# A change to a kernel

A Trainium2 kernel in raw Bass. Each change is traced through the code before it is run; then its result is given, and at the end why.

## The inputs

The reference program's inputs, by name, type and shape:

~~~text
L0_attn_x: float32 [8, 512, 128]
L0_attn_norm_w: float32 [128]
L0_attn_in_proj_w: float32 [772, 128]
L0_attn_conv_w: float32 [256, 1, 4]
L0_attn_conv_b: float32 [256]
L0_attn_A_log: float32 [4]
L0_attn_D: float32 [4]
L0_attn_dt_bias: float32 [4]
L0_attn_out_proj_w: float32 [128, 256]
L0_ffn_Wg: float32 [8, 128]
L0_ffn_W1: float32 [8, 512, 128]
L0_ffn_b1: float32 [8, 512]
L0_ffn_Wo: float32 [128, 256]
L0_ffn_bo: float32 [128]
L1_attn_ln_w: float32 [128]
L1_attn_ln_b: float32 [128]
L1_attn_Wh: float32 [128, 512]
L1_attn_bh: float32 [512]
L1_attn_Wqk: float32 [128, 128]
L1_attn_bqk: float32 [128]
L1_attn_qk_w: float32 [4, 128]
L1_attn_qk_b: float32 [4, 128]
L1_attn_rel_table: float32 [32]
L1_attn_Wout: float32 [256, 128]
L1_attn_bout: float32 [128]
L1_ffn_w_gate: int32 [384, 128]
L1_ffn_w_up: int32 [384, 128]
L1_ffn_w_down: int32 [128, 384]
~~~

## The kernel

This version passes the check below. Parts that the changes do not touch are left out, as marked.

~~~python
import concourse.bass as bass
from concourse import mybir
from contextlib import ExitStack
ALU = mybir.AluOpType
ACT = mybir.ActivationFunctionType
AX = mybir.AxisListType
F32 = mybir.dt.float32
F32R = mybir.dt.float32r
BF16 = mybir.dt.bfloat16
I32 = mybir.dt.int32
U32 = mybir.dt.uint32
P = 128
SEQS, TOK = 8, 512
CH = TOK // P
NT = SEQS * CH
HEADS, HD = 4, 64
INNER = HEADS * HD
EXPERTS, HID = 8, 256
GROUP = 32
FFN = 384
LN_EPS, RMS_EPS, TOP_EPS = 1e-5, 1e-6, 1e-9
# ... lines 22 to 25 left out
GTILES = tuple(2 * n // P + EXPERTS - 1 for n in GCAP)
# ... lines 27 to 37 left out
def build(nc, x_in, vectors, rows, in_wT, W1T, b1, squares, W4, b4, Wff, out):
    ctx = ExitStack()
    with ctx:
        def sb(name, shape, dt=F32):
            return ctx.enter_context(nc.sbuf_tensor(name, shape, dt))
        def sem(name):
            return ctx.enter_context(nc.semaphore(name))
        X = sb("X", [P, SEQS, CH, P])
        RES = sb("RES", [P, SEQS, CH, P])
# ... lines 47 to 49 left out
        def bank(b):
            return ps[:, b, :]
        ident = sb("ident", [P, P])
        identb = sb("identb", [P, P], BF16)
        zero = sb("zero", [P, P])
# ... lines 55 to 68 stand in the diff
        w_in_hi = sb("w_in_hi", [P, 772], F32R)
        w_in_lo = sb("w_in_lo", [P, 772], F32R)
        w_dt = sb("w_dt", [P, 2, HEADS], F32R)
        w1 = RES[:].rearrange("p s c d -> p s (c d)")
        w1_hi = sb("w1_hi", [P, EXPERTS, 512], F32R)
        w1_lo = sb("w1_lo", [P, EXPERTS, 512], F32R)
        columns = sb("columns", [P, 23])
        normw, convb, dskip, lnw, lnb = (columns[:, a:b] for a, b in ((0, 1), (9, 11), (11, 13), (13, 14), (14, 15)))
        convw = columns[:, 1:9].rearrange("p (h k) -> p h k", h=2)
        qkw, qkb = columns[:, 15:19], columns[:, 19:23]
        shared = sb("shared", [P, 296])
        alog, dtb, table = shared[:, 0:4], shared[:, 4:8], shared[0:GROUP, 8:40]
# ... lines 81 to 84 left out
        wg = w4[:, 640:648]
        w4s = sb("w4s", [P, 640])
# ... lines 87 to 94 left out
        Zr = [sb(f"Z{k}", [P, CH, P]) for k in range(4)]
        Z = Zr[0]
        add = sb("add", [P, CH, P])
        z_cols, near, before = w_in[:, 0:TOK], w_in[:, TOK:TOK + P], w_in[:, TOK + P:TOK + 2 * P]
        stats_t = sb("stats_t", [P, CH, 6])
# ... lines 100 to 106 stand in the diff
        x_shift = sb("x_shift", [P, SEQS, CH])
        x_rstd = sb("x_rstd", [P, SEQS, CH])
# ... lines 109 to 115 left out
        pickb = sb("pickb", [P, CH, EXPERTS], BF16)
# ... lines 117 to 123 stand in the diff
        weight = sb("weight", [P, SEQS, CH])
# ... lines 125 to 127 left out
        tile_expert = sb("tile_expert", [1, 2, 48], I32)
        tile_rows = sb("tile_rows", [1, 2, 48], I32)
        z1 = sb("z1", [P, CH, P])
# ... lines 131 to 137 stand in the diff
        g_rows = [nc.dram_tensor(f"g_rows{g}", [GTILES[g] * P, HID], F32, kind="Internal").ap() for g in range(2)]
        early = ExitStack()
        def sb(name, shape, dt=F32):
            return early.enter_context(nc.sbuf_tensor(name, shape, dt))
        XT_hi = sb("XT_hi", [P, SEQS, TOK], F32R)
        XT_lo = sb("XT_lo", [P, SEQS, TOK], F32R)
        NC = NT * HEADS
        dt_t, ecum_t, etail_t, dec_t = (sb(n, [P, SEQS, CH, HEADS]) for n in ("dt_t", "ecum_t", "etail_t", "dec_t"))
        expA = sb("expA", [P, HEADS])
        parts = sb("parts", [P, NT, P], BF16)
# ... lines 148 to 150 left out
        b1r = work[0:1]
# ... lines 152 to 154 left out
        lnb_avg = gz[1][:, 0, 0:P]
# ... lines 156 to 161 left out
        b4r = state[0:1, 0:640]
# ... lines 163 to 176 stand in the diff
        ZT_hi = [sb(f"ZT_hi{k}", [P, TOK], F32R) for k in range(2)]
# ... lines 178 to 199 left out
        x_loaded, w1_loaded, weights_loaded, rel_written, rel_loaded = (
            sem(n) for n in ("x_loaded", "w1_loaded", "weights_loaded", "rel_written", "rel_loaded"))
        consts, fillers = sem("consts"), sem("fillers")
        set_v, set_t, set_a, set_g = sem("set_v"), sem("set_t"), sem("set_a"), sem("set_g")
        parts_written, rows_moved, out_stored = sem("parts_written"), sem("rows_moved"), sem("out_stored")
# ... lines 205 to 215 stand in the diff
                             "wlo_made", "resD_made"))
        xs_made, ladd_made, x_final = sem("xs_made"), sem("ladd_made"), sem("x_final")
        taps_made, conv2_made = sem("A_taps"), sem("A_conv2")
        early_loaded, resA_made = sem("early_loaded"), sem("resA_made")
        proj_made, tap_made, conv_made, bc_made, th_made, xc_made, tz_made, gz_made = (
            sem("A_" + n) for n in ("proj", "tap", "conv", "bc", "th", "xc", "tz", "gz"))
        G_made, T_made, D_made, E_made, M_made, dtx_made, btok_made, wdtx_made = (
            sem("A_" + n) for n in ("G", "T", "D", "E", "M", "dtx", "btok", "wdtx"))
# ... lines 224 to 231 left out
        zvar_made, zpow_made, rvar_made, rpow_made, ln_step = (
            sem(n) for n in ("zvar", "zpow", "rvar", "rpow", "ln_step"))
# ... lines 234 to 246 left out
        NEARLY, NLOADS = 4, 4
# ... lines 248 to 276 left out
        def gseqs(g):
# ... lines 278 to 283 stand in the diff
            else:
# ... lines 285 to 287 left out
        SCATTER_AT = {14: ((0, 0),), 15: ((0, 1),), 16: ((0, 2),), 18: ((0, 3), (1, 0)), 19: ((1, 1),), 20: ((1, 2),),
                      22: ((1, 3), (2, 0)), 23: ((2, 1),), 24: ((2, 2),), 26: ((2, 3), (3, 0)), 27: ((3, 1),),
                      28: ((3, 2), (3, 3)), 30: ((4, 0),), 31: ((4, 1),), 32: ((4, 2), (4, 3)),
                      34: ((5, 0), (5, 1)), 35: ((5, 2), (5, 3)), 38: ((6, 0), (6, 1)), 39: ((6, 2), (6, 3)),
# ... lines 292 to 297 stand in the diff
        MOE_AT = (14, 16, 18, 20, 22, 24, 26, 28, 30, 32, 33, 34)
        @block.sync
        def _(sp):
            def x_pair(j):
                sp.dma_start(X[:].rearrange("p (j two) c d -> p j (two c) d", two=2)[:, j],
                             x_pairs[j].rearrange("(c p) d -> p c d", p=P)).then_inc(x_loaded, 16)
            def w1_pair(j):
                sp.dma_start(w1.rearrange("p (j two) n -> p j two n", two=2)[:, j],
                             w1_pairs[j].rearrange("e p n -> p e n")).then_inc(w1_loaded, 16)
# ... lines 307 to 322 left out
            for dst, src in ((out_weights[:], squares.rearrange("k p n -> p k n")), (w4[:], W4), (b4r[:], b4),
                             (wffn_i, Wff)):
                sp.dma_start(dst, src).then_inc(weights_loaded, 16)
            next_w1(2)
# ... lines 327 to 337 stand in the diff
            sp.wait_ge(fillers, 1)
            for g in range(P // GROUP):
                sp.dma_start(near[GROUP * g:GROUP * (g + 1), GROUP * g:GROUP * (g + 1)],
# ... lines 341 to 379 left out
            for i in range(0, SEQS):
                sp.wait_ge(x_final, i + 1)
                sp.dma_start(out[i].rearrange("(c p) d -> p c d", p=P), X[:, i]).then_inc(out_stored, 16)
            sp.wait_ge(out_stored, 16 * SEQS)
# ... lines 384 to 390 stand in the diff
            pool.memset(zero[:], 0.0).then_inc(set_g, 1)
# ... lines 392 to 419 stand in the diff
                pool.wait_ge(zvar_made, n - SEQS + 1)
                pool.wait_ge(z_made, n * CH)
                pool.tensor_tensor(rstds[:, 0:k], vars_t[:, 0:k], mhalf[:, 0:k], ALU.pow).then_inc(zpow_made, 1)
            def res_power(stage, i):
                pool.wait_ge(rvar_made, RES_AT[stage, i] + 1)
                pool.tensor_tensor(rtemp[:, 0] if stage == 2 else res_rstd[:, i], rvar[:], mhalf[:, 0], ALU.pow)\
# ... lines 426 to 446 left out
            def gate(step, place):
# ... lines 448 to 452 left out
# ... lines 453 to 464 stand in the diff
                    .then_inc(consts, 1)
            pool.memset(counts[:], 0.0).then_inc(consts, 1)
            pool.memset(onesb[:], 1.0).then_inc(consts, 1)
            pool.memset(upto[:], 1.0).then_inc(consts, 1)
            pool.wait_ge(consts, 11)
            pool.affine_select(out=upto[:], in_=upto[:], compare_op=ALU.is_ge, fill=0.0, base=0,
                               pattern=[[1, EXPERTS], [-1, EXPERTS]], channel_multiplier=0).then_inc(consts, 1)
            pool.affine_select(out=earlier[:], in_=onesb[:], compare_op=ALU.is_ge, fill=0.0, base=-1,
                               pattern=[[1, P]], channel_multiplier=-1).then_inc(consts, 1)
# ... lines 474 to 490 stand in the diff
# ... lines 491 to 493 left out
            def decayedA(i, c):
                pool.wait_ge(dtx_made, i * CH + c + 1)
                pool.wait_ge(S_made, i * 3 + c)
                pool.tensor_tensor(wdtx[:].rearrange("p (h d) -> p h d", h=HEADS),
# ... lines 498 to 595 left out
        def _(act):
# ... lines 597 to 601 left out
            def z(stage, i, tiles=range(CH)):
                n = stage * SEQS + i
                if tiles[0] == 0:
                    act.wait_ge(scale_made, n + 1)
# ... lines 606 to 610 left out
                    elif stage == 2 and i < 2:
                        act.wait_ge(z_cols_T, SEQS)
# ... lines 613 to 623 stand in the diff
            def gate(step, place):
                for i, at in gate_at(step):
                    if place == 0 and at in (5, 6):
                        z(1, i, range(2 * at - 10, 2 * at - 8))
                    if place == 0 and at == 7:
                        act.wait_ge(z_cols_T, i + 1)
                        act.wait_ge(logits_made, i)
                        act.activation(z_cols, bank(7), ACT.Copy).then_inc(z_cols_made, 1)
            act.wait_ge(early_loaded, 16 * NEARLY)
            act.activation(expA[:], alog[:], ACT.Exp).then_inc(expA_made, 1)
            act.wait_ge(set_v, 1)
# ... lines 635 to 661 stand in the diff
                act.activation(u[:, half], bank(half), ACT.Identity, bias=convb[:, half:half + 1],
                               scale=convw[:, half, 3:4]).then_inc(tap_made, 1)
                if half == 1:
                    act.wait_ge(conv2_made, i * 3)
                    for k in range(1, 4):
                        act.activation(taps[k - 1], bank(1), ACT.Identity,
                                       scale=convw[:, 1, 3 - k:4 - k]).then_inc(taps_made, 1)
# ... lines 669 to 680 stand in the diff
# ... lines 681 to 867 left out
        def _(dve):
            steps_ln = [0]
            def ln_op(ins):
                steps_ln[0] += 1
                ins.then_inc(ln_step, 1)
            def stats(stage, i):
                bn_stats(stage, i)
                bn_aggr(stage, i)
            def scales(stage, i):
                n = stage * SEQS + i
                dve.wait_ge(zpow_made, n - SEQS + 1)
                dve.wait_ge(z_made, n * CH)
                k = 1 if stage == 2 else 0
                if stage == 3:
                    dve.scalar_tensor_tensor(shift[:], mv[:, :, 0], -1.0, rstds[:, k], ALU.mult, ALU.mult)\
                       .then_inc(scale_made, 1)
                else:
                    ln_op(dve.scalar_tensor_tensor(prod[:], mv[:, :, 0], -1.0, rstds[:, k], ALU.mult, ALU.mult))
                    dve.wait_ge(ln_step, steps_ln[0])
                    dve.tensor_scalar(shift[:], prod[:], 1.0, None, ALU.add).then_inc(scale_made, 1)
                if stage == 2:
                    dve.tensor_copy(x_rstd[:, i], rstds[:, 0]).then_inc(xs_made, 1)
                    dve.scalar_tensor_tensor(x_shift[:, i], mv[:, :, 0], -1.0, rstds[:, 0], ALU.mult, ALU.mult)\
                       .then_inc(xs_made, 1)
            def bn_stats(stage, i):
                n = stage * SEQS + i
                dve.wait_ge(mv_made, n * CH)
                if stage > 0:
                    dve.wait_ge(x_new, n - SEQS + 1)
                for c in range(CH):
                    dve.bn_stats(stats_t[:, c], X[:, i, c]).then_inc(stats_made, 1)
            def bn_aggr(stage, i):
                n = stage * SEQS + i
                dve.wait_ge(stats_made, (n + 1) * CH)
                dve.wait_ge(scale_made, n)
                for c in range(CH):
                    dve.bn_aggr(mv[:, c], stats_t[:, c]).then_inc(mv_made, 1)
                if stage > 0:
                    dve.wait_ge(mv_made, (n + 1) * CH)
                    dve.wait_ge(zpow_made, n - SEQS)
                    ins = dve.tensor_scalar(vars_t[:, 0], mv[:, :, 1], LN_EPS, None, ALU.add)
                    if stage == 2:
                        ins = dve.tensor_scalar(vars_t[:, 1], mv[:, :, 1], 1.0 + LN_EPS, LN_EPS * LN_EPS, ALU.mult, ALU.add)
                    ins.then_inc(zvar_made, 1)
# ... lines 912 to 932 left out
            def lo(stage, i, dst, src):
                dve.wait_ge(hi_made, HI_AT[stage] + i + 1)
                dve.tensor_tensor(dst, bank(5), src.bitcast(F32), ALU.subtract).then_inc(lo_made, 1)
# ... lines 936 to 1083 left out
            def gate(step, place):
                for i, at in gate_at(step):
# ... lines 1086 to 1099 left out
                        x_add(1, i)
# ... lines 1101 to 1137 stand in the diff
                dve.tensor_scalar(shifted[:, 0:16], table[:, 0:16], root, None, ALU.mult).then_inc(shifted_made, 1)
                for k in sorted(set(BUCKETS[16:])):
                    first, many = BUCKETS.index(k), BUCKETS.count(k)
# ... lines 1141 to 1176 stand in the diff
                else:
                    dve.wait_ge(conv_made, i * 3 + k - 1)
# ... lines 1179 to 1206 stand in the diff
                return a.rearrange("p (h d) -> p h d", h=HEADS)
            def byhead(a, i, c):
                return a[:, i, c, :].unsqueeze(2).to_broadcast([P, HEADS, HD])
# ... lines 1210 to 1285 left out
                    stepA(i, c, par, first, last)
            convA(0, 3)
            xcA(0, 0, 0)
            xcA(0, 0, 1)
            add_biases()
            gzA(0, 0, 0)
            gzA(0, 0, 1)
            chunk_in(0, 0)
            decayed(0, 0)
            dve.wait_ge(consts, 13)
# ... lines 1296 to 1481 left out
        def _(pe):
# ... lines 1483 to 1487 left out
            def keep_busy(many, b):
                for k in range(many):
                    pe.matmul(bank(b).rearrange("p (k n) -> p k n", k=4), identb[:],
                              identb[:].unsqueeze(1).to_broadcast([P, 4, P]), start=True, stop=True)
# ... lines 1492 to 1499 left out
            def gate(step, place):
                for i, at in gate_at(step):
# ... lines 1502 to 1537 left out
                    if place == 0 and at == 7:
                        pe.wait_ge(z_made, (SEQS + i + 1) * CH)
                        pe.wait_ge(st_made, 3 * min(step // CH + 1, SEQS))
                        pe.wait_ge(z_cols_made, i)
                        for c in range(CH):
                            ins = pe.transpose(bank(7)[:, cols(c)], Zr[i % 4][:, c], ident[:])
                        ins.then_inc(z_cols_T, 1)
            def zt(par, c=None):
                part = slice(0, TOK) if c is None else cols(c)
# ... lines 1547 to 1582 stand in the diff
                        (bc_made, i * 2 + 1), (bc_made, i * 2 + 2)][k]
                if not (k < 2 and isinstance(i, int) and i == 0):
                    pe.wait_ge(*used)
                col = PROJ[k]
                split3(bank(k % 2), (w_in_hi[:, col:col + P], w_in_lo[:, col:col + P]),
                       (XT_hi[:, i, :], XT_lo[:, i, :])).then_inc(proj_made, 1)
            def chunk_in(i, c, par):
                t = i * CH + c
# ... lines 1591 to 1596 stand in the diff
# ... lines 1597 to 1600 left out
                pe.matmul(bank(4), identb[:], far4[:].rearrange("p h i -> p (h i)"), start=True, stop=False)
                pe.matmul(bank(4), parts[:, t, :], headrows_neg[:].rearrange("p h i -> p (h i)"), start=False, stop=False)
# ... lines 1603 to 1621 left out
# ... lines 1622 to 1627 stand in the diff
# ... lines 1628 to 1662 left out
# ... lines 1663 to 1689 stand in the diff
# ... lines 1690 to 1946 left out
~~~

## The check

Each version is built for the chip and then run in the instruction-level simulator with its race detector on. The run must end, and the outputs must be finite and agree with the reference within bounds. A version can fail by a data race, a semaphore race, a deadlock, NaN or inf, wrong values, a read of memory that it has not written, or a refusal by the build. The simulator fills memory that was never written with NaN and refuses most reads of bytes that still belong to an earlier tile. The race detector takes semaphore waits and drains, with what follows from them, as order. Queue order serves between TensorE's matmuls and transposes, except in the row-tile case below; on another engine it does not order a compute instruction's write after an earlier compute instruction's read, whatever the distance. It also counts as data races, when nothing orders them, two engines on one PSUM bank and 32-partition quadrant, reads included; two matmuls from different row tiles of one tiling mode into one bank and quadrant; and two Pool instructions in which different Q7 cores both read or both write the same 16 partitions, the cores being counted from each operand's start partition. A wait on an engine's compute instruction covers its earlier compute instructions. Most reads of SBUF or PSUM bytes last written under another tensor's name are refused, padding included.

## Change 1, to the kernel above

~~~diff
--- before.py
+++ after.py
@@ -55,14 +55,14 @@
         onesb = sb("onesb", [P, P], BF16)
         earlier = sb("earlier", [P, P], BF16)
         squares4 = sb("squares4", [P, 4, P])
-        negavg, avgrow, cumneg, allneg = squares4[:, 0], squares4[0:1, 1], squares4[:, 2], squares4[:, 3]
+        centre, avgrow, cumneg, allneg = squares4[:, 0], squares4[0:1, 1], squares4[:, 2], squares4[:, 3]
         lg, top = (squares4[:, 2 * k:2 * k + 2].rearrange("p a (s c e) -> p (a s) c e", s=SEQS // 2, c=CH) for k in range(2))
         far4 = sb("far4", [P, HEADS, P], BF16)
         mhalf = sb("mhalf", [P, 2, CH])
         iota8 = sb("iota8", [P, EXPERTS])
-        tilei = sb("tilei", [P, 64], I32)
+        rowpick = sb("rowpick", [P, 2, CH, EXPERTS])
+        tilei = rowpick[:].rearrange("p k c e -> p (k c e)").bitcast(I32)
         tilef = sb("tilef", [P, 64])
-        iota8i = tilei[:, 0:EXPERTS]
         regions = sb("regions", [P, 2, EXPERTS])
         upto = sb("upto", [P, EXPERTS, EXPERTS])
         w_in = sb("w_in", [P, 772])
@@ -100,7 +100,9 @@
         mv = sb("mv", [P, CH, 2])
         vars_t = sb("vars_t", [P, 2, CH])
         rstds = sb("rstds", [P, 2, CH])
-        negmean = sb("negmean", [P, CH])
+        lndiff = sb("lndiff", [P, 1])
+        rstds0 = sb("rstds0", [P, 2, 2, CH])
+        shift0 = sb("shift0", [P, 2, CH])
         prod = sb("prod", [P, CH])
         shift = sb("shift", [P, CH])
         credit = sb("credit", [1, 5])
@@ -117,7 +119,6 @@
         seqcount = sb("seqcount", [P, EXPERTS])
         counts = sb("counts", [P, SEQS + 1, EXPERTS], BF16)
         rowbase = sb("rowbase", [P, CH, EXPERTS])
-        rowpick = sb("rowpick", [P, 2, CH, EXPERTS])
         dest = sb("dest", [P, SEQS, 2, CH], U32)
         back = sb("back", [P, SEQS, 2, CH], U32)
         second = sb("second", [P, SEQS, CH])
@@ -131,7 +132,6 @@
         rstats_t = sb("rstats_t", [P, CH, 6])
         rmv = sb("rmv", [P, CH, 2])
         rvar = sb("rvar", [P, CH])
-        rnegmean = sb("rnegmean", [P, CH])
         scratch = nc.dram_tensor("rel_scratch", [GROUP * 65], F32, kind="Internal").ap()
         parts_scratch = nc.dram_tensor("parts_scratch", [P * 3 * P], BF16, kind="Internal").ap()
         z_rows = [nc.dram_tensor(f"z_rows{g}", [GROWS[g], P], F32, kind="Internal").ap() for g in range(2)]
@@ -163,14 +163,17 @@
         tails = sb("tails", [P, 8, P])
         ytok = tails[:, 0:4].rearrange("p (k c) d -> p k (c d)", k=2)
         yf = tails[:, 4:8].rearrange("p (k c) d -> p k c d", k=2)
-        sm = tails
+        HALF = NC // 2
+        sm = [tails[:, :, 0:HALF], Zr[3][:].rearrange("p c d -> p (c d)").rearrange("p (k n) -> p k n", k=8)]
         assert NC == P
         dtx = sb("dtx", [P, 2, INNER])
         wdtx = sb("wdtx", [P, INNER])
-        cparts = wdtx[:, 0:3 * NC // 2].bitcast(BF16).rearrange("p (q n) -> p q n", q=3)
+        spare = Zr[2][:].rearrange("p c d -> p (c d)")
+        cparts = [a.bitcast(BF16).rearrange("p (q n) -> p q n", q=3) for a in (wdtx[:, 0:3 * HALF // 2], spare[:, 0:3 * HALF // 2])]
         Edec = sb("Edec", [P, 2, HEADS, P])
         Mdec = Edec
-        cpartsT = Edec[:, 0].rearrange("p h i -> p (h i)")[:, 0:3 * P // 2].bitcast(BF16).rearrange("p (q n) -> p q n", q=3)
+        cpartsT = [a[0:HALF, 0:3 * P // 2].bitcast(BF16).rearrange("p (q n) -> p q n", q=3)
+                   for a in (Edec[:, 0].rearrange("p h i -> p (h i)"), spare[:, P:])]
         early.close()
         def sb(name, shape, dt=F32):
             return ctx.enter_context(nc.sbuf_tensor(name, shape, dt))
@@ -205,11 +208,11 @@
         x_new, stats_made, mv_made, scale_made, z_made = (
             sem(n) for n in ("x_new", "stats_made", "mv_made", "scale_made", "z_made"))
         zT_made, hi_made, lo_made = sem("zT_made"), sem("hi_made"), sem("lo_made")
-        pool_step = sem("pool_step")
+        zvar0_made, zpow0_made, cumexp_made = (sem(n) for n in ("zvar0_made", "zpow0_made", "cumexp_made"))
         resB_made, resB_tile, resC_made, rstats_made, rmv_made = (
             sem(n) for n in ("resB_made", "resB_tile", "resC_made", "rstats_made", "rmv_made"))
-        fold_made, folded, w1hi_made, w1lo_made, dt_made = (
-            sem(n) for n in ("fold_made", "folded", "w1hi_made", "w1lo_made", "dt_made"))
+        fold_made, w1hi_made, w1lo_made, dt_made = (
+            sem(n) for n in ("fold_made", "w1hi_made", "w1lo_made", "dt_made"))
         step_v, step_a = sem("step_v"), sem("step_a")
         expA_made, cum_in_psum, cum_copied, parts_made, partsT_in_psum, shifted_made, wlo_made, resD_made = (
             sem(n) for n in ("expA_made", "cum_in_psum", "cum_copied", "parts_made", "partsT_in_psum", "shifted_made",
@@ -278,6 +281,8 @@
             return slice(g * SPLIT, SPLIT + g * (SEQS - SPLIT))
         def gate_at(step):
             return [(i, step - CH * (i + 1)) for i in range(SEQS)]
+        def partsT_bank(b):
+            return (bank(6)[0:HALF, 0:3 * P // 2], bank(2)[0:HALF, P:P + 3 * P // 2])[b].bitcast(BF16)
         def resB_done(engine, i):
             if i < 3:
                 engine.wait_ge(resB_tile, (i + 1) * CH)
@@ -292,6 +297,7 @@
                       42: ((7, 0), (7, 1)), 43: ((7, 2), (7, 3))}
         GATE_END = CH * SEQS + 13
         H_BANKS = (0, 1, 3, 5)
+        CUM_BANKS = (4, 2)
         MOE_BANKS = (2, 7)
         GATE_BANKS, UP_BANKS = (0, 4, 3), (1, 2, 6)
         EARLY_D = 2
@@ -327,11 +333,14 @@
             next_x(3)
             next_w1(3)
             sp.wait_ge(fillers, 1)
-            sp.wait_ge(parts_made, 6)
-            sp.dma_start(parts_scratch.rearrange("(p q n) -> p q n", q=3, n=P), cpartsT).then_inc(parts_written, 16)
-            sp.wait_ge(parts_written, 16)
-            sp.dma_start(parts[0:3 * HEADS, :, :], parts_scratch.rearrange("(t r n) -> r t n", r=3 * HEADS, n=P))\
-              .then_inc(rows_moved, 16)
+            for b in range(2):
+                half = slice(b * HALF * 3 * P, (b + 1) * HALF * 3 * P)
+                sp.wait_ge(parts_made, 6 * b + 6)
+                sp.dma_start(parts_scratch[half].rearrange("(p q n) -> p q n", q=3, n=P), cpartsT[b])\
+                  .then_inc(parts_written, 16)
+                sp.wait_ge(parts_written, 16 * b + 16)
+                sp.dma_start(parts[0:3 * HEADS, b * NT // 2:(b + 1) * NT // 2, :],
+                             parts_scratch[half].rearrange("(t r n) -> r t n", r=3 * HEADS, n=P)).then_inc(rows_moved, 16)
             sp.wait_ge(shifted_made, 2 + len(set(BUCKETS[16:])))
             sp.dma_start(scratch.rearrange("(p n) -> p n", n=65), shifted[:]).then_inc(rel_written, 16)
             sp.wait_ge(rel_written, 16)
@@ -384,7 +393,7 @@
         @block.gpsimd
         def _(pool):
             pool.memset(ident[:], 0.0).then_inc(set_g, 1)
-            pool.memset(negavg, -1.0 / P).then_inc(set_g, 1)
+            pool.memset(centre, -1.0 / P).then_inc(set_g, 1)
             pool.memset(avgrow, 1.0 / P).then_inc(set_g, 1)
             pool.memset(mhalf[:], -0.5).then_inc(set_g, 1)
             pool.memset(allneg, -1.0).then_inc(set_g, 1)
@@ -392,28 +401,20 @@
             pool.wait_ge(set_g, 6)
             pool.affine_select(out=ident[:], in_=ident[:], compare_op=ALU.not_equal, fill=1.0, base=0,
                                pattern=[[-1, P]], channel_multiplier=1).then_inc(consts, 1)
+            pool.affine_select(out=centre, in_=centre, compare_op=ALU.not_equal, fill=1.0 - 1.0 / P, base=0,
+                               pattern=[[-1, P]], channel_multiplier=1).then_inc(set_g, 1)
             pool.affine_select(out=cumneg, in_=allneg, compare_op=ALU.is_ge, fill=0.0, base=0,
                                pattern=[[1, P]], channel_multiplier=-1).then_inc(consts, 1)
-            pool.iota(tilei[:], pattern=[[1, 64]], base=0, channel_multiplier=0).then_inc(consts, 1)
+            pool.iota(tilei, pattern=[[1, 64]], base=0, channel_multiplier=0).then_inc(consts, 1)
             pool.wait_ge(consts, 3)
-            pool.tensor_copy(tilef[:], tilei[:]).then_inc(consts, 1)
+            pool.tensor_copy(tilef[:], tilei).then_inc(consts, 1)
             pool.tensor_copy(identb[:], ident[:]).then_inc(consts, 1)
-            def scales(i, done):
-                pool.wait_ge(mv_made, (i + 1) * CH)
-                pool.wait_ge(scale_made, i)
-                pool.wait_ge(xs_made, i)
-                m, v = mv[:, :, 0], mv[:, :, 1]
-                pool.tensor_scalar(negmean[:], m, -1.0, None, ALU.mult).then_inc(pool_step, 1)
-                pool.tensor_scalar(vars_t[:, 0], v, LN_EPS, None, ALU.add).then_inc(pool_step, 1)
-                pool.tensor_scalar(vars_t[:, 1], v, 1.0 + RMS_EPS, LN_EPS * RMS_EPS, ALU.mult, ALU.add)\
-                    .then_inc(pool_step, 1)
-                pool.wait_ge(pool_step, done + 3)
-                pool.wait_ge(z_made, i * CH)
-                pool.tensor_tensor(rstds[:], vars_t[:], mhalf[:], ALU.pow).then_inc(pool_step, 1)
-                pool.wait_ge(pool_step, done + 4)
-                pool.tensor_tensor(shift[:], negmean[:], rstds[:, 1], ALU.mult).then_inc(scale_made, 1)
-                pool.tensor_copy(x_rstd[:, i, :], rstds[:, 0]).then_inc(xs_made, 1)
-                return done + 4
+            def power0(i):
+                pool.wait_ge(zvar0_made, i + 1)
+                if i > 1:
+                    pool.wait_ge(xs_made, i - 1)
+                    pool.wait_ge(z_made, (i - 1) * CH)
+                pool.tensor_tensor(rstds0[:, i % 2], vars_t[:], mhalf[:], ALU.pow).then_inc(zpow0_made, 1)
             def power(stage, i):
                 n = stage * SEQS + i
                 k = 2 if stage == 2 else 1
@@ -453,12 +454,12 @@
                 if place == 1:
                     for i, c in SCATTER_AT.get(step, ()):
                         scatter(i, c)
-            done = scales(0, 0)
+            power0(0)
             pool.wait_ge(set_a, 2)
             pool.tensor_tensor(w_dt[:, 1], w_in[:, 768:772], w_dt[:, 0].bitcast(F32), ALU.subtract).then_inc(wlo_made, 1)
             pool.tensor_tensor(w_in_lo[:], w_in[:], w_in_hi[:].bitcast(F32), ALU.subtract).then_inc(wlo_made, 1)
             for i in range(1, SEQS):
-                done = scales(i, done)
+                power0(i)
             pool.tensor_copy(iota8[:], tilef[:, 0:EXPERTS]).then_inc(consts, 1)
             for g in range(2):
                 pool.tensor_scalar(regions[:, g], tilef[:, 0:EXPERTS], float(GCAP[g]), None, ALU.mult)\
@@ -474,17 +475,17 @@
             pool.memset(parts[:].bitcast(F32), 0.0).then_inc(set_g, 1)
             pool.memset(headrows[:], 1.0).then_inc(set_g, 1)
             pool.memset(far4[:], 0.0).then_inc(set_g, 1)
-            pool.wait_ge(set_g, 9)
+            pool.wait_ge(set_g, 10)
             pool.affine_select(out=headrows[:], in_=headrows[:], compare_op=ALU.is_ge, fill=0.0, base=0,
                                pattern=[[-3, HEADS], [0, P]], channel_multiplier=1).then_inc(set_g, 1)
             pool.affine_select(out=far4[:], in_=far4[:], compare_op=ALU.is_ge, fill=FAR, base=0,
                                pattern=[[0, HEADS], [1, P]], channel_multiplier=-1).then_inc(set_g, 1)
-            pool.wait_ge(set_g, 11)
+            pool.wait_ge(set_g, 12)
             pool.affine_select(out=headrows[:], in_=headrows[:], compare_op=ALU.is_ge, fill=0.0, base=2,
                                pattern=[[3, HEADS], [0, P]], channel_multiplier=-1).then_inc(set_g, 1)
-            pool.wait_ge(set_g, 12)
+            pool.wait_ge(set_g, 13)
             pool.tensor_scalar(headrows_neg[:], headrows[:], -1.0, None, ALU.mult).then_inc(set_g, 1)
-            pool.wait_ge(set_g, 13)
+            pool.wait_ge(set_g, 14)
             pool.memset(near, FAR).then_inc(fillers, 1)
             pool.memset(before, 1.0 / GROUP).then_inc(fillers, 1)
             pool.wait_ge(fillers, 2)
@@ -613,11 +614,15 @@
                         act.wait_ge(scattered[i], 2 * CH * 16 * 2)
                     else:
                         act.wait_ge(zT_made, HI_AT[stage] + (i - 1 if stage == 2 else i))
+                if stage == 1 and i == 2:
+                    act.wait_ge(parts_written, 32)
+                if stage == 1 and i == 3:
+                    act.wait_ge(parts_made, 12)
                 dst = Zr[z_ring(stage, i)]
-                k = 1 if stage in (0, 2) else 0
+                rstd, bias = (rstds0[:, i % 2, 1], shift0[:, i % 2]) if stage == 0 else (rstds[:, 1 if stage == 2 else 0], shift[:])
                 for c in tiles:
-                    act.activation(dst[:, c], X[:, i, c], ACT.Identity, bias=shift[:, c:c + 1],
-                                   scale=rstds[:, k, c:c + 1]).then_inc(z_made, 1)
+                    act.activation(dst[:, c], X[:, i, c], ACT.Identity, bias=bias[:, c:c + 1],
+                                   scale=rstd[:, c:c + 1]).then_inc(z_made, 1)
             def input_z(i, c, made):
                 act.activation(z1[:, c], X[:, i, c], ACT.Identity, bias=x_shift[:, i, c:c + 1],
                                scale=x_rstd[:, i, c:c + 1]).then_inc(made, 1)
@@ -635,27 +640,33 @@
             act.activation(w_in_hi[:], w_in[:], ACT.Copy).then_inc(set_a, 1)
             act.activation(w_dt[:, 0], w_in[:, 768:772], ACT.Copy).then_inc(set_a, 1)
             def w1_part(i):
-                act.wait_ge(folded, i + 1)
-                act.activation(w1_hi[:, i, :], w1[:, i, :], ACT.Copy).then_inc(w1hi_made, 1)
-            def stage0(i, par, first=False, last=False):
-                if not first:
+                act.wait_ge(fold_made, i + 1)
+                act.activation(w1_hi[:, i, :], bank(i % 2), ACT.Copy).then_inc(w1hi_made, 1)
+            def dt_exp(b):
+                act.wait_ge(step_v, 17 * b + 2)
+                act.activation(sm[b][:, 1], sm[b][:, 0], ACT.Abs).then_inc(step_a, 1)
+                act.wait_ge(step_a, 2 * b + 1)
+                act.activation(sm[b][:, 2], sm[b][:, 1], ACT.Exp, scale=-1.0).then_inc(step_a, 1)
+            def cum_exp(b):
+                part = slice(b * SEQS // 2, (b + 1) * SEQS // 2)
+                act.wait_ge(cum_copied, 2 * b + 2)
+                for dst, src in ((ecum_t, sm[b][:, 3]), (etail_t, sm[b][:, 4]), (dec_t, bank(CUM_BANKS[b])[:, HALF:2 * HALF])):
+                    act.activation(dst[:, part].rearrange("p s c h -> p (s c h)"), src, ACT.Exp).then_inc(cumexp_made, 1)
+            def stage0(i):
+                if i > 1:
                     act.wait_ge(dt_made, i - 1)
                 hi(0, i, XT_hi[:, i, :])
-                if not last:
+                if i + 1 < SEQS:
                     z(0, i + 1)
+                if i == 4:
+                    dt_exp(0)
+                if i == 6:
+                    cum_exp(0)
                 w1_part(i)
             z(0, 0)
-            for par in range(2):
-                stage0(par, par, first=True)
-            for i in range(2, SEQS - 3, 2):
-                stage0(i, 0)
-                stage0(i + 1, 1)
-            stage0(SEQS - 2, 0)
-            stage0(SEQS - 1, 1, last=True)
-            act.wait_ge(step_v, 2)
-            act.activation(sm[:, 1], sm[:, 0], ACT.Abs).then_inc(step_a, 1)
-            act.wait_ge(step_a, 1)
-            act.activation(sm[:, 2], sm[:, 1], ACT.Exp, scale=-1.0).then_inc(step_a, 1)
+            for i in range(SEQS):
+                stage0(i)
+            dt_exp(1)
             def tapA(i, half):
                 act.wait_ge(proj_made, i * 6 + half + 1)
                 act.wait_ge(xc_made, i * 2)
@@ -669,12 +680,7 @@
             act.wait_ge(set_v, 3)
             for half in range(2):
                 tapA(0, half)
-            def small(a):
-                return a[:].rearrange("p s c h -> p (s c h)")
-            act.wait_ge(cum_copied, 2)
-            act.activation(small(ecum_t), sm[:, 3], ACT.Exp).then_inc(step_a, 1)
-            act.activation(small(etail_t), sm[:, 4], ACT.Exp).then_inc(step_a, 1)
-            act.activation(small(dec_t), bank(4)[:, 0:NC], ACT.Exp).then_inc(step_a, 1)
+            cum_exp(1)
             def tanhA(i, half, par, free):
                 act.wait_ge((conv_made, conv2_made)[half], i * 3 + 3)
                 if free is not None:
@@ -1101,37 +1107,78 @@
                     if place == 2 and at == 3:
                         stats(1, i)
             dve.memset(credit[:, 1:2], 0.0).then_inc(hf_made, DCREDIT)
-            dve.wait_ge(x_loaded, 16)
-            stats(0, 0)
-            dve.wait_ge(early_loaded, 16 * NEARLY)
-            dve.tensor_scalar(w_in[:], w_in[:], normw[:], None, ALU.mult).then_inc(set_v, 1)
-            stats(0, 1)
+            def vars0(i):
+                bn_aggr(0, i)
+                dve.wait_ge(mv_made, (i + 1) * CH)
+                dve.wait_ge(zpow0_made, i)
+                dve.tensor_scalar(vars_t[:, 0], mv[:, :, 1], LN_EPS, None, ALU.add)
+                dve.tensor_scalar(vars_t[:, 1], mv[:, :, 1], 1.0 + RMS_EPS, LN_EPS * RMS_EPS, ALU.mult, ALU.add)\
+                   .then_inc(zvar0_made, 1)
+            def scales0(i):
+                dve.wait_ge(zpow0_made, i + 1)
+                if i > 1:
+                    dve.wait_ge(z_made, (i - 1) * CH)
+                dve.scalar_tensor_tensor(shift0[:, i % 2], mv[:, :, 0], -1.0, rstds0[:, i % 2, 1], ALU.mult, ALU.mult)\
+                   .then_inc(scale_made, 1)
+                dve.tensor_copy(x_rstd[:, i], rstds0[:, i % 2, 0]).then_inc(xs_made, 1)
             def w1lo(i):
                 dve.wait_ge(w1hi_made, i + 1)
-                dve.tensor_tensor(w1_lo[:, i, :], w1[:, i, :], w1_hi[:, i, :].bitcast(F32), ALU.subtract)\
-                   .then_inc(w1lo_made, 1)
-            def stage0(i, par, first=False, last=False):
-                if not last:
-                    if par == 0:
-                        dve.wait_ge(x_loaded, (i + 4) * 8)
-                    stats(0, i + 2)
-                lo(0, i, XT_lo[:, i, :], XT_hi[:, i, :])
-                if not first:
-                    w1lo(i - 1)
-                dve.wait_ge(fold_made, i + 1)
-                dve.tensor_tensor(w1[:, i, :], w1[:, i, :], bank(par), ALU.add).then_inc(folded, 1)
-            stage0(0, 0, first=True)
-            stage0(1, 1)
-            for i in range(2, SEQS - 3, 2):
-                stage0(i, 0)
-                stage0(i + 1, 1)
-            dve.tensor_scalar(convw[:], convw[:], 0.5, None, ALU.mult).then_inc(set_v, 1)
-            dve.tensor_scalar(convb[:], convb[:], 0.5, None, ALU.mult).then_inc(set_v, 1)
+                dve.tensor_tensor(w1_lo[:, i, :], bank(i % 2), w1_hi[:, i, :].bitcast(F32), ALU.subtract).then_inc(w1lo_made, 1)
+            cb = lambda a: a.unsqueeze(1).to_broadcast([P, NT // 2, HEADS])
+            th3 = lambda a: a.rearrange("p (t h) -> p t h", h=HEADS)
+            steps = [0]
+            def step(ins):
+                steps[0] += 1
+                ins.then_inc(step_v, 1)
+                dve.wait_ge(step_v, steps[0])
+            def dt_in(b):
+                dve.wait_ge(dt_made, (b + 1) * SEQS // 2)
+                raw = bank(2 + b)[:, 0:2 * HALF].rearrange("p (t k h) -> p t k h", k=2, h=HEADS)
+                step(dve.tensor_tensor(th3(sm[b][:, 0]), raw[:, :, 0], cb(dtb[:]), ALU.add))
+                step(dve.tensor_tensor(th3(sm[b][:, 0]), th3(sm[b][:, 0]), raw[:, :, 1], ALU.add))
+            def dt_steps(b):
+                m = sm[b]
+                dt = dt_t[:, b * SEQS // 2:(b + 1) * SEQS // 2].rearrange("p s c h -> p (s c h)")
+                dve.wait_ge(step_a, 2 * b + 2)
+                step(dve.tensor_scalar(m[:, 5], m[:, 2], 2.0, None, ALU.add))
+                step(dve.reciprocal(m[:, 6], m[:, 5]))
+                step(dve.tensor_tensor(m[:, 7], m[:, 2], m[:, 6], ALU.mult))
+                step(dve.tensor_tensor(m[:, 5], m[:, 7], m[:, 7], ALU.mult))
+                step(dve.tensor_scalar(m[:, 6], m[:, 5], 1.0 / 15, None, ALU.mult))
+                for k in (13, 11, 9, 7, 5, 3):
+                    step(dve.scalar_tensor_tensor(m[:, 6], m[:, 6], 1.0 / k, m[:, 5], ALU.add, ALU.mult))
+                step(dve.scalar_tensor_tensor(m[:, 6], m[:, 6], 1.0, m[:, 7], ALU.add, ALU.mult))
+                step(dve.tensor_scalar(m[:, 1], m[:, 0], 0.0, None, ALU.max))
+                step(dve.scalar_tensor_tensor(dt, m[:, 6], 2.0, m[:, 1], ALU.mult, ALU.add))
+                dve.wait_ge(expA_made, 1)
+                step(dve.tensor_tensor(th3(m[:, 7]), th3(dt), cb(expA[:]), ALU.mult))
+                assert steps[0] == 17 * (b + 1)
+            def cum_parts(b):
+                m, cum = sm[b], bank(CUM_BANKS[b])
+                done = 6 * b
+                dve.wait_ge(cum_in_psum, 2 * b + 2)
+                dve.tensor_copy(m[:, 3], cum[:, 0:HALF]).then_inc(cum_copied, 1)
+                dve.wait_ge(cum_copied, 2 * b + 1)
+                dve.tensor_tensor(m[:, 4], cum[:, HALF:2 * HALF], m[:, 3], ALU.subtract).then_inc(cum_copied, 1)
+                dve.tensor_copy(cparts[b][:, 0], m[:, 3]).then_inc(parts_made, 1)
+                dve.wait_ge(parts_made, done + 1)
+                dve.tensor_tensor(m[:, 5], m[:, 3], cparts[b][:, 0], ALU.subtract).then_inc(parts_made, 1)
+                dve.wait_ge(parts_made, done + 2)
+                dve.tensor_copy(cparts[b][:, 1], m[:, 5]).then_inc(parts_made, 1)
+                dve.wait_ge(parts_made, done + 3)
+                dve.tensor_tensor(m[:, 6], m[:, 5], cparts[b][:, 1], ALU.subtract).then_inc(parts_made, 1)
+                dve.wait_ge(parts_made, done + 4)
+                dve.tensor_copy(cparts[b][:, 2], m[:, 6]).then_inc(parts_made, 1)
+            def parts_rows(b):
+                dve.wait_ge(partsT_in_psum, b + 1)
+                dve.tensor_copy(cpartsT[b], partsT_bank(b).rearrange("p (q n) -> p q n", q=3)).then_inc(parts_made, 1)
             def other_weights():
                 dve.wait_ge(weights_loaded, 16 * NLOADS)
                 dve.tensor_scalar(out_weights[:, 0:4], out_weights[:, 0:4], 0.5, None, ALU.mult).then_inc(set_v, 1)
                 dve.tensor_scalar(w4s[:], w4[:, 0:640], lnw[:], None, ALU.mult).then_inc(set_v, 1)
-                dve.tensor_scalar(lnb_avg, allneg, lnb[:], -1.0 / P, ALU.mult, ALU.mult).then_inc(set_v, 1)
+                ln_op(dve.tensor_tensor(lndiff[:], lnw[:], lnb[:], ALU.subtract))
+                dve.wait_ge(ln_step, steps_ln[0])
+                dve.tensor_scalar(lnb_avg, allneg, lndiff[:], 1.0 / P, ALU.mult, ALU.mult).then_inc(set_v, 1)
                 dve.memset(shifted[:], 0.0).then_inc(shifted_made, 1)
                 dve.wait_ge(shifted_made, 1)
                 root = float(P) ** 0.5
@@ -1141,36 +1188,43 @@
                     dve.tensor_scalar(shifted[:, first:first + many], table[:, k:k + 1].to_broadcast([GROUP, many]),
                                       root, None, ALU.mult).then_inc(shifted_made, 1)
                 dve.tensor_copy(wffn[:], wffn_i).then_inc(set_v, 1)
+            def stage0(i):
+                if i + 2 < SEQS:
+                    if i % 2 == 0:
+                        dve.wait_ge(x_loaded, (i + 4) * 8)
+                    bn_stats(0, i + 2)
+                if i + 1 < SEQS:
+                    scales0(i + 1)
+                if i + 2 < SEQS:
+                    vars0(i + 2)
+                if i == 6:
+                    dve.tensor_scalar(convw[:], convw[:], 0.5, None, ALU.mult).then_inc(set_v, 1)
+                    dve.tensor_scalar(convb[:], convb[:], 0.5, None, ALU.mult).then_inc(set_v, 1)
+                lo(0, i, XT_lo[:, i, :], XT_hi[:, i, :])
+                if i == 4:
+                    dt_in(0)
+                if i == 5:
+                    dt_steps(0)
+                if i == 6:
+                    cum_parts(0)
+                if i == 7:
+                    parts_rows(0)
+                if i > 0:
+                    w1lo(i - 1)
+            dve.wait_ge(x_loaded, 16)
+            bn_stats(0, 0)
+            vars0(0)
+            dve.wait_ge(early_loaded, 16 * NEARLY)
+            dve.tensor_scalar(w_in[:], w_in[:], normw[:], None, ALU.mult).then_inc(set_v, 1)
+            scales0(0)
+            bn_stats(0, 1)
+            vars0(1)
+            for i in range(SEQS):
+                stage0(i)
+            dt_in(1)
+            w1lo(SEQS - 1)
+            dt_steps(1)
             other_weights()
-            stage0(SEQS - 2, 0, last=True)
-            stage0(SEQS - 1, 1, last=True)
-            w1lo(SEQS - 1)
-            cb = lambda a: a.unsqueeze(1).to_broadcast([P, NT, HEADS])
-            th3 = lambda a: a.rearrange("p (t h) -> p t h", h=HEADS)
-            flat = lambda a: a[:].rearrange("p s c h -> p (s c h)")
-            steps = [0]
-            def step(ins):
-                steps[0] += 1
-                ins.then_inc(step_v, 1)
-                dve.wait_ge(step_v, steps[0])
-            dve.wait_ge(dt_made, SEQS)
-            dt_raw = bank(2)[:, 0:2 * NC].rearrange("p (t k h) -> p t k h", k=2, h=HEADS)
-            step(dve.tensor_tensor(th3(sm[:, 0]), dt_raw[:, :, 0], cb(dtb[:]), ALU.add))
-            step(dve.tensor_tensor(th3(sm[:, 0]), th3(sm[:, 0]), dt_raw[:, :, 1], ALU.add))
-            dve.wait_ge(step_a, 2)
-            step(dve.tensor_scalar(sm[:, 5], sm[:, 2], 2.0, None, ALU.add))
-            step(dve.reciprocal(sm[:, 6], sm[:, 5]))
-            step(dve.tensor_tensor(sm[:, 7], sm[:, 2], sm[:, 6], ALU.mult))
-            step(dve.tensor_tensor(sm[:, 5], sm[:, 7], sm[:, 7], ALU.mult))
-            step(dve.tensor_scalar(sm[:, 6], sm[:, 5], 1.0 / 15, None, ALU.mult))
-            for k in (13, 11, 9, 7, 5, 3):
-                step(dve.scalar_tensor_tensor(sm[:, 6], sm[:, 6], 1.0 / k, sm[:, 5], ALU.add, ALU.mult))
-            step(dve.scalar_tensor_tensor(sm[:, 6], sm[:, 6], 1.0, sm[:, 7], ALU.add, ALU.mult))
-            step(dve.tensor_scalar(sm[:, 1], sm[:, 0], 0.0, None, ALU.max))
-            step(dve.scalar_tensor_tensor(flat(dt_t), sm[:, 6], 2.0, sm[:, 1], ALU.mult, ALU.add))
-            dve.wait_ge(expA_made, 1)
-            step(dve.tensor_tensor(th3(sm[:, 7]), th3(flat(dt_t)), cb(expA[:]), ALU.mult))
-            assert steps[0] == 17
             def convA(i, k):
                 if k == 1:
                     dve.wait_ge(tap_made, i * 2 + 1)
@@ -1179,28 +1233,14 @@
                 dve.scalar_tensor_tensor(u[:, 0, k:], bank(0)[:, 0:TOK - k], convw[:, 0, 3 - k:4 - k],
                                          u[:, 0, k:], ALU.mult, ALU.add).then_inc(conv_made, 1)
             convA(0, 1)
-            dve.wait_ge(cum_in_psum, 2)
-            dve.tensor_copy(sm[:, 3], bank(3)[:, 0:NC]).then_inc(cum_copied, 1)
-            dve.wait_ge(cum_copied, 1)
-            dve.tensor_tensor(sm[:, 4], bank(4)[:, 0:NC], sm[:, 3], ALU.subtract).then_inc(cum_copied, 1)
-            dve.tensor_copy(cparts[:, 0], sm[:, 3]).then_inc(parts_made, 1)
-            dve.wait_ge(parts_made, 1)
-            dve.tensor_tensor(sm[:, 5], sm[:, 3], cparts[:, 0], ALU.subtract).then_inc(parts_made, 1)
-            dve.wait_ge(parts_made, 2)
-            dve.tensor_copy(cparts[:, 1], sm[:, 5]).then_inc(parts_made, 1)
-            dve.wait_ge(parts_made, 3)
-            dve.tensor_tensor(sm[:, 6], sm[:, 5], cparts[:, 1], ALU.subtract).then_inc(parts_made, 1)
-            dve.wait_ge(parts_made, 4)
-            dve.tensor_copy(cparts[:, 2], sm[:, 6]).then_inc(parts_made, 1)
+            cum_parts(1)
             convA(0, 2)
-            dve.wait_ge(partsT_in_psum, 1)
-            dve.tensor_copy(cpartsT, bank(5).bitcast(BF16)[:, 0:3 * P].rearrange("p (q n) -> p q n", q=3))\
-               .then_inc(parts_made, 1)
+            parts_rows(1)
             def add_biases():
                 dve.wait_ge(set_t, 1)
                 dve.tensor_tensor(w4s[:, 0:512], w4s[:, 0:512], bank(7), ALU.add).then_inc(set_v, 1)
                 dve.tensor_tensor(w4s[:, 512:640], w4s[:, 512:640], bank(6)[:, 0:P], ALU.add).then_inc(set_v, 1)
-                dve.tensor_tensor(wg[:], wg[:], bank(6)[:, P:P + EXPERTS], ALU.add).then_inc(set_v, 1)
+                dve.tensor_copy(wg[:], bank(6)[:, P:P + EXPERTS]).then_inc(set_v, 1)
                 dve.wait_ge(consts, 4)
                 dve.tensor_scalar(tilerow[:], tilef[0:1], float(P * P), None, ALU.mult).then_inc(set_v, 1)
             def heads(a):
@@ -1547,36 +1587,46 @@
                 return ZT_hi[par][:, part], ZT_lo[par][:, part]
             pe.wait_ge(consts, 5)
             keep_busy(22, 6)
-            def stage0(i, par):
-                keep_busy(2, 6)
+            def dt_cum(b):
+                pe.wait_ge(step_v, 17 * (b + 1))
+                cum = bank(CUM_BANKS[b])
+                pe.matmul(cum[:, 0:HALF], cumneg, sm[b][:, 7], start=True, stop=True).then_inc(cum_in_psum, 1)
+                pe.matmul(cum[:, HALF:2 * HALF], allneg, sm[b][:, 7], start=True, stop=True).then_inc(cum_in_psum, 1)
+            def parts_T(b):
+                pe.wait_ge(parts_made, 6 * b + 5)
+                for q in range(3):
+                    ins = pe.transpose(partsT_bank(b)[:, q * P:(q + 1) * P], cparts[b][:, q], identb[:])
+                ins.then_inc(partsT_in_psum, 1)
+            def stage0(i):
                 zT(0, i)
-                pe.wait_ge(w1_loaded, (i + 2) * 8 if par == 0 else (i + 1) * 8)
+                pe.wait_ge(w1_loaded, (i // 2 + 1) * 16)
                 pe.wait_ge(early_loaded, 16 * NEARLY)
-                pe.wait_ge(folded, max(i - 1, 0) if isinstance(i, int) else i - 1)
-                pe.matmul(bank(par), negavg, w1[:, i, :], start=True, stop=False)
-                pe.matmul(bank(par), avgrow, b1r[:, i, :], start=False, stop=True).then_inc(fold_made, 1)
-                keep_busy(3, 6)
+                if i > 1:
+                    pe.wait_ge(w1lo_made, i - 1)
+                pe.matmul(bank(i % 2), centre, w1[:, i, :], start=True, stop=False)
+                pe.matmul(bank(i % 2), avgrow, b1r[:, i, :], start=False, stop=True).then_inc(fold_made, 1)
+                if i == 6:
+                    dt_cum(0)
+                if i == 7:
+                    parts_T(0)
                 pe.wait_ge(lo_made, i + 1)
                 pe.wait_ge(wlo_made, 2)
                 for c in range(CH):
-                    dst = bank(2)[:, 0:2 * NC].rearrange("p (s c r) -> p s c r", s=SEQS, c=CH)[:, i, c]
+                    dst = bank(2 + i // 4)[:, 0:2 * HALF].rearrange("p (s c r) -> p s c r", s=SEQS // 2, c=CH)[:, i % 4, c]
                     zh, zl = XT_hi[:, i, cols(c)], XT_lo[:, i, cols(c)]
                     pe.matmul(dst[:, 0:2 * HEADS], zh, w_dt[:].rearrange("p k h -> p (k h)"), start=True, stop=False,
                               skip_group_check=True)
                     ins = pe.matmul(dst[:, 0:HEADS], zl, w_dt[:, 0], start=False, stop=True, skip_group_check=True)
                 ins.then_inc(dt_made, 1)
-            for par in range(2):
-                stage0(par, par)
-            for i in range(2, SEQS - 1, 2):
-                stage0(i, 0)
-                stage0(i + 1, 1)
+            for i in range(SEQS):
+                stage0(i)
             def bias_products():
                 pe.wait_ge(set_v, 6)
+                pe.wait_ge(parts_made, 6)
                 for dst, part in ((bank(7), slice(0, 512)), (bank(6)[:, 0:P], slice(512, 640))):
                     pe.matmul(dst, lnb_avg, w4[:, part], start=True, stop=False)
-                    pe.matmul(dst, avgrow, b4r[:, part], start=False, stop=False)
-                    pe.matmul(dst, negavg, w4s[:, part], start=False, stop=True)
-                pe.matmul(bank(6)[:, P:P + EXPERTS], negavg, wg[:], start=True, stop=True).then_inc(set_t, 1)
+                    pe.matmul(dst, avgrow, b4r[:, part], start=False, stop=True)
+                pe.matmul(bank(6)[:, P:P + EXPERTS], centre, wg[:], start=True, stop=True).then_inc(set_t, 1)
             PROJ = [256, 384, 512, 640, 0, 128]
             def projA(i, k):
                 used = [(gz_made, i * 2 - 1), (gz_made, i * 2), (conv_made, i * 3 + 3), (taps_made, i * 3 + 3),
@@ -1591,6 +1641,11 @@
                 if c == 0:
                     pe.wait_ge(xc_made, i * 2 + 2)
                     pe.wait_ge(bc_made, i * 2 + 1)
+                    if i == 0:
+                        pe.wait_ge(step_v, 17 + 2)
+                        pe.wait_ge(cumexp_made, 3)
+                    if i == SEQS // 2:
+                        pe.wait_ge(rows_moved, 32)
                 pe.wait_ge(dtx_made, t)
                 for half in range(2):
                     ins = pe.transpose(bank(3)[:, cols(half)], xc[par][:, half, cols(c)], ident[:])
@@ -1622,6 +1677,8 @@
             def yT_A(t, c):
                 pe.wait_ge(y_made, t + 1)
                 pe.wait_ge(yf_made, 2 * t)
+                if t == 0:
+                    pe.wait_ge(parts_made, 12)
                 for half in range(2):
                     ins = pe.transpose(bank(2)[:, cols(half)], ytok[:, c % 2, cols(half)], ident[:])
                 ins.then_inc(YT_made, 1)
@@ -1663,27 +1720,19 @@
             def stageA(i, par, first=False, last=False):
                 for c in range(CH):
                     stepA(i, c, par, first, last)
-            pe.wait_ge(folded, SEQS)
-            pe.wait_ge(lo_made, 1)
+            pe.wait_ge(w1lo_made, SEQS)
             projA(0, 0)
             projA(0, 1)
-            bias_products()
-            keep_busy(10, 3)
-            pe.wait_ge(step_v, 17)
-            pe.matmul(bank(3)[:, 0:NC], cumneg, sm[:, 7], start=True, stop=True).then_inc(cum_in_psum, 1)
-            pe.matmul(bank(4)[:, 0:NC], allneg, sm[:, 7], start=True, stop=True).then_inc(cum_in_psum, 1)
-            pe.wait_ge(parts_made, 5)
-            pe.wait_ge(lo_made, SEQS)
-            for q in range(3):
-                ins = pe.transpose(bank(5).bitcast(BF16)[:, q * P:(q + 1) * P], cparts[:, q], identb[:])
-            ins.then_inc(partsT_in_psum, 1)
+            dt_cum(1)
             for k in range(2, 6):
                 projA(0, k)
-            pe.wait_ge(parts_made, 6)
+            pe.wait_ge(lo_made, SEQS)
             pairsA(0, 0)
+            pe.wait_ge(cumexp_made, 6)
+            parts_T(1)
+            bias_products()
             pe.wait_ge(rows_moved, 16)
             pe.wait_ge(fillers, 1)
-            pe.wait_ge(step_a, 5)
             chunk_in(0, 0, 0)
             pe.wait_ge(set_v, 10)
             pe.wait_ge(consts, 13)
~~~

### Trace

1. Hunks in order.
   - `negavg` becomes `centre`, and `tilei` becomes a view of `rowpick`.
   - `negmean` and `rnegmean` go. `lndiff`, `rstds0` and `shift0` come.
   - `sm`, `cparts` and `cpartsT` become two halves, on tails/Zr[3], wdtx/Zr[2] and Edec/Zr[2].
   - `folded` and `pool_step` go. `zvar0_made`, `zpow0_made` and `cumexp_made` come.
   - `partsT_bank` uses banks 6 and 2, and `CUM_BANKS` is (4, 2).
   - SP moves the parts in two trips.
   - Pool gains an affine_select on `centre` and `power0`, and its `set_g` thresholds rise by one.
   - ACT reads w1 from PSUM, and `dt_exp`/`cum_exp` are split.
   - DVE takes over the stage 0 scales and the split dt work.
   - PE gets `dt_cum`, `parts_T`, new folds and a new order after stage 0.

2. Constants. Six memsets give set_g 6, and `centre`'s select makes 7. The three memsets of parts, headrows and far4 make 10, matching `wait_ge(set_g, 10)`; then come 12, 13 and 14. PE's first use of `centre` follows `wait_ge(consts, 5)`. The fifth increment is identb's copy, later on Pool, and a wait covers earlier instructions. For `tilei`, rowpick has 2*4*8 = 64 words, the same tensor name, so the iota fits.

3. Does the stage 0 scale chain overwrite live data?
   - vars0(i) waits `zpow0_made, i` before writing vars_t, so power0(i-1) has read it.
   - power0(2) waits xs_made 1 and z_made 4, so scales0(0) and z(0,0) are done with slot 0. power0(7) waits 6 and 24.
   - bn_aggr(0,i) waits `scale_made, n`. scales0(i-1) comes after vars0(i-1) on DVE, so both readers of mv are done.
   - shift0's reuse waits `z_made, (i - 1) * CH`.
   - x_rstd's copy keeps xs_made at one per sequence.
   These are ordered.

4. Fold banks. PE writes bank(i%2) with centre and avgrow. ACT copies it after fold_made i+1, and DVE subtracts after w1hi_made i+1. PE's next write waits `w1lo_made, i - 1`, that is w1lo(i-2). The value is w1 minus its column mean plus b1/P, equal to the old sum. For i=7, w1lo_made 6 comes from the end of DVE's stage0(6).

5. Does stage 0 stall at the inserted work?
   - i=4: DVE dt_in(0) needs dt_made 4, from PE stage0(3), which needs lo_made 4, already given. ACT dt_exp(0) then gets step_v 2.
   - i=5: dt_steps(0) gets step_a 2 and reaches step_v 17.
   - i=6: PE dt_cum(0) writes bank 4 before its lo wait. DVE does lo(6), then cum_parts(0) with cum_in_psum 2. ACT cum_exp(0) gets cum_copied 2.
   - i=7: PE parts_T(0) needs parts_made 5, given in DVE stage0(6). DVE parts_rows(0) follows and gives 6.
   Stage 0 runs through on the printed waits.

6. PSUM of the halves. dt raw is in bank 2 for i<4 and in bank 3 after, so DVE reads bank 2 while PE writes bank 3. dt_cum(1) overwrites bank 2 after step_v 34, past dt_in(0). ACT reads bank 2 after cum_copied 4, and parts_T(1) waits cumexp_made 6. Bank 3 in chunk_in waits step_v 19, and bank 4 waits cumexp_made 3. The parts transpose gives [64,128] bf16, three of them in 192 words.

7. After stage 0, does the new PE order agree with DVE's? PE, in issue order: `wait_ge(w1lo_made, SEQS)`, projA(0,0), projA(0,1), dt_cum(1), `for k in range(2, 6): projA(0, k)`, `wait_ge(lo_made, SEQS)`, pairsA(0,0), `wait_ge(cumexp_made, 6)`, `parts_T(1)`. DVE: dt_in(1), w1lo(7), dt_steps(1), other_weights, `convA(0, 1)`, `cum_parts(1)`, `convA(0, 2)`, `parts_rows(1)`, and only later `convA(0, 3)`.

8. Run it.
   - w1lo_made 8 arrives and banks 0 and 1 are projected. dt_steps(1) raises step_v to 34, so dt_cum(1) runs and cum_in_psum is 4.
   - DVE: convA(0,1) gives conv_made 1. cum_parts(1) raises parts_made from 6 to 11. convA(0,2) waits conv_made 1 and gives 2. parts_rows(1) waits `partsT_in_psum, b + 1` = 2, while parts_T(0) has given only 1.
   - PE: projA(0,2) takes entry 2 of `used`, `(conv_made, i * 3 + 3)` = 3. The exemption is `k < 2`, so the wait stands.

9. Can anything else make conv_made 3? `convA` increments it once per call, with k = 1, 2, 3 for each sequence. ACT's tanhA expects `i * 3 + 3`, and convA's own threshold `i * 3 + k - 1` fits only that count. The third call is printed after parts_rows(1) in the same DVE stream. The lines between them are partly left out, but they cannot run while DVE stands at its wait. The second partsT_in_psum comes only from parts_T(1), which PE issues after projA(0,2). So PE waits for DVE's convA(0,3), and DVE waits for PE's parts_T(1). The old order had the transposes ahead of the `range(2, 6)` projections, which is what kept the cycle open.

10. The remaining places, briefly. z(1,2) waits parts_written 32 and z(1,3) parts_made 12, which cover Zr[2] and Zr[3]; stage 0's ring slots are in left-out lines. bias_products' threshold set_v 6 still falls on lnb_avg: 1 normw, 2 and 3 conv, 4, 5, 6. lnb_avg + avgrow·b4 gives (lnw−lnb) times allneg/P, that is lnb−lnw averaged; added to w4s this matches the old three products.

11. Weighing. No race was found in the printed stage 0 lines. The cycle in steps 8 and 9 depends on no timing, because each engine's instruction stream is in order. The forecast is that PE stops at projA(0,2) and DVE at parts_rows(1), with the other engines stalling behind them, before any output is stored.

Verdict before the run: it deadlocks (chance of passing: 3 in 100).

### Result

The version deadlocked.

~~~text
DeadlockException: Deadlock detected!
simulate(): machine quiescent with 41 timeline(s) still parked — deadlock:
  core 0 I-1764: parked on SemWait { wait: SyncWait { sync_type: semaphore, id: 153, ant_name: Some("A_conv"), wait_mode: sem_ge_imm, wait_value: Some(3), wait_reg: None }, receive_overhead_ns: 8 }
  core 0 I-3461: parked on SemWait { wait: SyncWait { sync_type: semaphore, id: 140, ant_name: Some("partsT_in_psum"), wait_mode: sem_ge_imm, wait_value: Some(2), wait_reg: None }, receive_overhead_ns: 7 }
[cut]
~~~

## Trying a fix

Steps 7 to 9 found this cycle: the cut message shows `A_conv` short of 3 at `projA(0, 2)` and `partsT_in_psum` short of 2 at `parts_rows(1)`. The transposes must precede the later projections. Separately, both row transfers share `rows_moved`, which makes the wait for 16 race.

~~~diff
--- before.py
+++ after.py
@@ -340,4 +340,5 @@
                   .then_inc(parts_written, 16)
                 sp.wait_ge(parts_written, 16 * b + 16)
+                sp.wait_ge(rows_moved, 16 * b)
                 sp.dma_start(parts[0:3 * HEADS, b * NT // 2:(b + 1) * NT // 2, :],
                              parts_scratch[half].rearrange("(t r n) -> r t n", r=3 * HEADS, n=P)).then_inc(rows_moved, 16)
@@ -1725,10 +1726,10 @@
             projA(0, 1)
             dt_cum(1)
+            pe.wait_ge(cumexp_made, 6)
+            parts_T(1)
             for k in range(2, 6):
                 projA(0, k)
             pe.wait_ge(lo_made, SEQS)
             pairsA(0, 0)
-            pe.wait_ge(cumexp_made, 6)
-            parts_T(1)
             bias_products()
             pe.wait_ge(rows_moved, 16)
~~~

Before `parts_T(1)` PE now needs only `cumexp_made` 6 and `parts_made` 11, which follow from the first two projections and `dt_cum(1)`. DVE can then pass `parts_rows(1)` and reach `convA(0, 3)`. The new SP wait orders the second transfer's increments after the first's. `bias_products` still follows `pairsA(0, 0)`, whose waits are left out; a second cycle or a race over reused tiles there is the main risk. Chance of passing: 77 in 100.

The patched version passed the check.

The pass confirms that the new order of PE's stream removes the cycle; DVE's stream was not changed. The `rows_moved` wait was not tested alone; the patched version was not run on a chip. The patch cures the fault by putting `projA(0, 2)` and the later projections behind the transposes again, as in the kernel above. The try's "must precede" is too strict: moving `parts_rows(1)` on DVE to a place after `convA(0, 3)` would also take away this cycle. Whether it would stall elsewhere, for instance at the `bc_made` waits of `projA`, depends on left-out lines. The try puts the `A_conv` wait "at `projA(0, 2)`", but the message names no engine: ACT's `tanhA` also waits for 3, and a number below DVE's points rather to ACT.

## Why change 1 failed

The rule comes from the code: each engine passes its waits in program order. Before the change the transposes stood ahead of `projA(0, 2)`, so DVE could pass its copy of them and go on to `convA(0, 3)`. A chip would hang too, since the Trainium skill's page on debugging hangs lists unsatisfiable semaphore waits as a cause.

For `rows_moved`, an increment that a wait did not count must be ordered after the wait or after the increments counted. The first kernel made one row transfer, so the question did not arise.

The trace in hindsight. The forecast was right. Steps 7 to 9 decided it, by setting the two streams side by side and counting the increments; these steps hold.

Step 9 rested partly on left-out DVE lines, but rightly closed them, since they stand behind the parked wait. Step 10 left stage 0's ring slots open; the patched version passed with them unchanged. The survey passed over `rows_moved`, on which two DMAs count in this version. The patched version orders them, but whether the check would have refused the unordered pair was not run.

To carry over. When one engine's work is split or moved past other waits, list each engine's waits and increments in issue order across the move, and check that no increment needed by one sits behind a wait that the other must satisfy later. When one DMA becomes two on one semaphore, check also what orders the second's increments.
